# A change to a kernel

A Trainium2 kernel in raw Bass. Each change is traced through the code before it is run; then its result is given, and at the end why.

## The inputs

From the reference program:

~~~python
kernel_name = 'mk_gnn_ffn_d1_gnn_r32_7790d2'
~~~

The reference program's inputs, by name, type and shape:

~~~text
x: float32 [3125, 256]
src: int32 [50000]
dst: int32 [50000]
edge_attr_4: float32 [50000, 4]
edge_attr_8: float32 [50000, 8]
node_vec1: float32 [3125, 1]
L0_gnn_W_sc0: float32 [64, 64]
L0_gnn_W_sc1: float32 [64, 64]
L0_gnn_W_lin1_0: float32 [64, 64]
L0_gnn_W_lin1_1: float32 [64, 64]
L0_gnn_fc_w0: float32 [8, 64]
L0_gnn_fc_w1: float32 [64, 256]
L0_gnn_W_lin2_0: float32 [128, 64]
L0_gnn_W_lin2_1: float32 [128, 64]
L0_ffn_Wr: float32 [256, 8]
L0_ffn_W1s: float32 [256, 1024]
L0_ffn_b1s: float32 [1024]
L0_ffn_W2s: float32 [1024, 256]
L0_ffn_b2s: float32 [256]
L0_ffn_W1p: float32 [8, 256, 1024]
L0_ffn_b1p: float32 [8, 1024]
L0_ffn_W2p: float32 [8, 1024, 256]
L0_ffn_b2p: float32 [8, 256]
~~~

## The kernel

This version passes the check below. Parts that the changes do not touch are left out, as marked.

~~~python
from contextlib import ExitStack
import numpy as np
import concourse.bass as bass
from concourse import mybir
ALU = mybir.AluOpType
ACT = mybir.ActivationFunctionType
F32 = mybir.dt.float32
F32R = mybir.dt.float32r
I32 = mybir.dt.int32
AX_X = mybir.AxisListType.X
P = 128
NODES, FEAT, EDGES = 3125, 256, 50000
MUL, NB, RN, NUM_NEIGH = 64, 8, 64, 16.0
HID, EXPERTS = 1024, 8
EPS = 1e-5
NT = -(-NODES // P)
NPAD = NT * P
GROUP = 5
NG = NT // GROUP
C = 4
# ... lines 21 to 26 left out
ITER = 8
PAIR = 2
TOK = 256
SUB = TOK // P
LEAST = 3
TILES = 2 * NPAD // TOK + 2 + LEAST * (EXPERTS - 2)
PIECES = 8
PLACES = (TILES + 2) * SUB
SLOTS = P * PLACES
KC = FEAT // P
FC = HID // P
SH = GROUP * P
SHH = SH // 2
WW = KC * HID + FC * FEAT
# ... lines 41 to 48 left out
def gnn_moe_kernel(nc, x, src_t, dst_t, dst_w, sh_t, ele_t, z_t, w_sc0, w_sc1, w_l0, w_l1, fc0, fc1, w_20, w_21,
# ... lines 50 to 57 left out
    base_d = dram("base_d", (NPAD, FEAT))
    slots_d = dram("slots_d", (SLOTS, 2), I32)
    with ExitStack() as whole:
        def keep(name, shape, dt=F32):
            return whole.enter_context(nc.sbuf_tensor(name, shape, dt))
# ... lines 63 to 66 left out
        counts_i = keep("counts_i", [1, 2 * EXPERTS + 1], I32)
# ... lines 68 to 70 left out
        raw = keep("x_raw", [P, WW])
# ... lines 72 to 76 left out
        w_in, whi_done, wlo_done = (whole.enter_context(nc.semaphore(n)) for n in ("w_in", "whi_done", "wlo_done"))
        with ExitStack() as graph:
            def gkeep(name, shape, dt=F32):
                return graph.enter_context(nc.sbuf_tensor(name, shape, dt))
            y_sb = gkeep("y_sb", [P, BLOCKS + 2, FEAT])
            zo = gkeep("zo", [P, NT])
            with ExitStack() as edges:
                def ekeep(name, shape, dt=F32):
                    return edges.enter_context(nc.sbuf_tensor(name, shape, dt))
# ... lines 86 to 90 left out
                src_sb = ekeep("src_sb", [P, T, C], I32)
                dst_all = ekeep("dst_all", [P, T, C])
                w0 = ekeep("w0", [2 * NB, P])
                fc_w = ekeep("fc_w", [P, 4, MUL])
                sh_all = ekeep("sh_all", [P, T, C, 4])
# ... lines 96 to 102 stand in the diff
def chain_of(eng, sem):
    done = [0]
    def link(ins):
        done[0] += 1
        ins.then_inc(sem, 1)
        eng.wait_ge(sem, done[0])
    return link
def node_block(nc, v):
    x, z_t, dst_w = v["x"], v["z_t"], v["dst_w"]
    zo, sh_all, base_d, raw = v["zo"], v["sh_all"], v["base_d"], v["raw"]
# ... lines 113 to 117 left out
    assert NG % 2 == 1
    with ExitStack() as ctx:
        def sb(name, shape, dt=F32):
            return ctx.enter_context(nc.sbuf_tensor(name, shape, dt))
        def pb(name):
# ... lines 123 to 128 stand in the diff
        zs = sb("zs", [P, NT])
        wpair = sb("wpair", [P, 2, 4 * MUL])
        stats = sb("stats", [P, GROUP, 6])
        mv = sb("mv", [P, GROUP, 2])
        root = sb("root", [P, GROUP])
        rstd = sb("rstd", [P, GROUP])
        eps = sb("eps", [P, 1])
        warm = sb("warm", [P, 1])
# ... lines 137 to 143 stand in the diff
        again = sb("again", [P, 2])
        dst_i = sb("dst_i", [T, STEP], I32)
        dst_f = sb("dst_f", [T, STEP])
# ... lines 147 to 159 left out
        residue_i = sb("residue_i", [P, T, C], I32)
        psT = [pb(f"node_psT{i}") for i in range(2)]
        psH = [pb(f"node_psH{i}") for i in range(2)]
        z_in, w_in, dst_in, tab_in = sem("z_in"), sem("nw_in"), sem("dst_in"), sem("tab_in")
# ... lines 164 to 172 stand in the diff
        passed = sem("passed")
        x_ready, stats_done, aggr_done, root_done = sem("x_ready"), sem("stats_done"), sem("aggr_done"), sem("root_done")
        rstd_done = sem("rstd_done")
# ... lines 176 to 179 left out
        def _(sp):
            sp.dma_start(z_sb[:], z_t).then_inc(z_in, 16)
            for g in range(NG):
                if g == 1:
# ... lines 184 to 186 left out
                    sp.wait_ge(w_in, 16 * 8)
# ... lines 188 to 212 left out
            for part, half, side, cols, block_w in ((top, 0, 0, top, w_c), (bottom, 0, 0, bottom, w_c),
# ... lines 214 to 216 left out
                sp.dma_start(w_mix[part, half, side, cols], block_w).then_inc(u_w_in, 16)
            sp.dma_start(v["wr"][:], v["w_r"].rearrange("(k p) e -> p k e", p=P)).then_inc(u_w_in, 16)
            sp.dma_start(v["b1_sb"][:].rearrange("p e f -> p (e f)"), v["b1"]).then_inc(u_w_in, 16)
            for g in range(NG):
                sp.wait_ge(based, (g + 1) * GROUP)
                sp.dma_start(base_d.rearrange("(t p) f -> p t f", p=P)[:, GROUP * g:GROUP * (g + 1), :],
# ... lines 223 to 231 stand in the diff
            link(pool.memset(wpair[:], 0.0))
            pool.memset(w_mix[:], 0.0).then_inc(mix_zero, 1)
            pool.sem_inc(wzero, 1)
# ... lines 235 to 249 left out
            def base_of(g):
                for j in range(GROUP):
                    t = g * GROUP + j
                    pool.wait_ge(s_ready, t + 1 + 2)
                    pool.sem_inc(base_go, 1)
# ... lines 255 to 257 left out
                    pool.tensor_tensor(s_row[:, MUL:].rearrange("p (c u) -> p c u", c=3),
                                       s_row[:, MUL:].rearrange("p (c u) -> p c u", c=3),
                                       x_row[:, MUL:].rearrange("p (u c) -> p c u", c=3), ALU.add).then_inc(based, 1)
# ... lines 261 to 263 left out
        def _(dve):
            link = chain_of(dve, dve_step)
            def normalize(g, tile):
# ... lines 267 to 277 left out
                nc.vector.reciprocal(rstd[:], root[:]).then_inc(rstd_done, 1)
                dve.wait_ge(rstd_done, g + 1)
                for j in range(GROUP):
# ... lines 281 to 284 left out
                    nc.vector.tensor_scalar(xn[:, j, MUL:].rearrange("p (c u) -> p u c", c=3),
                                            row[:, MUL:].rearrange("p (u c) -> p u c", c=3),
                                            mv[:, j, 0:1], rstd[:, j:j + 1],
                                            ALU.subtract, ALU.mult).then_inc(xn_ready, 1)
# ... lines 289 to 292 left out
            nc.vector.tensor_scalar(zo[:], z_sb[:], OUT_SCALE, None, ALU.mult).then_inc(zscaled, 1)
# ... lines 294 to 330 left out
        def _(act):
# ... lines 332 to 335 left out
            for pair in range(2):
                for half, (lin, own) in enumerate([(w_l0, w_sc0), (w_l1, w_sc1)] if pair == 0
                                                  else [(w_l1, w_sc1)] * 2):
                    rows = slice(MUL * half, MUL * half + MUL)
                    act.dma_start(wpair[rows, pair, MUL * half:MUL * half + MUL], lin).then_inc(w_in, 16)
                    act.dma_start(wpair[rows, pair, 2 * MUL + MUL * half:3 * MUL + MUL * half], own
                                  ).then_inc(w_in, 16)
            def square_root(g):
                act.wait_ge(aggr_done, g + 1)
                nc.scalar.activation(root[:], mv[:, :, 1], ACT.Sqrt, bias=eps[:]).then_inc(root_done, 1)
            def copy_columns(g, q, j):
# ... lines 347 to 349 left out
                nc.scalar.activation(xT[:, i, :], psT[i][:, 0:FEAT], ACT.Copy).then_inc(xT_ready, 1)
            def copy_rows(h, g, q, j):
# ... lines 352 to 354 left out
                if j == 0:
                    act.wait_ge(h_out[q], 16 * h + 16)
# ... lines 357 to 360 left out
            def group(h, q, more):
# ... lines 362 to 372 left out
                act.dma_start(h_tab.rearrange("(t p) f -> p t f", p=P)[:, at(first, GROUP), :],
                              h_ring[:, q, :, :]).then_inc(h_out[q], 16)
# ... lines 375 to 378 left out
            for q in range(2):
                act.sem_inc(h_out[q], 16)
            copy_columns(0, 0, 0)
            with act.Fori(0, NG // 2) as h:
# ... lines 383 to 392 stand in the diff
            pe.sem_inc(mixed, 2)
            pe.wait_ge(consts, 1)
            pe.wait_ge(pool_step, 5)
            pe.wait_ge(w_in, 16 * 8)
# ... lines 397 to 423 left out
def edge_block(nc, v):
    src_sb, dst_all, w0, fc_w, sh_all = v["src_sb"], v["dst_all"], v["w0"], v["fc_w"], v["sh_all"]
    raw, whi0, wlo0, w_in, iota_row, ident = v["raw"], v["whi0"], v["wlo0"], v["w_in"], v["iota_row"], v["ident"]
    first_node, rounds_i, y_sb = v["first_node"], v["rounds_i"], v["y_sb"]
    block_f, mask, residue = v["block_f"], v["mask"], v["residue"]
    zo, logits, base_d = v["zo"], v["logits"], v["base_d"]
# ... lines 430 to 435 stand in the diff
    CHUNK = 4
    ROOT_STEPS = 12
    CHUNKS = -(-T // CHUNK)
    ITERS = T // ITER
    IN_LOOP = ITERS - 1
    AWAY = 8192
    PIECE = WW // ITER
    MOST = PAIR + 1
    assert T - ITERS * ITER == 2 and PAIR == 2 and CHUNK * 2 == ITER and NT == 2 * ITERS + 1
    with ExitStack() as ctx:
        def sb(name, shape, dt=F32):
            return ctx.enter_context(nc.sbuf_tensor(name, shape, dt))
        def pb(name):
# ... lines 449 to 454 stand in the diff
        window = sb("window", [P, T])
        row_t = sb("row_t", [1, T])
        low_row = sb("low_row", [1, T], I32)
# ... lines 458 to 460 left out
        rows = [wlo0[:, C * FEAT * i:C * FEAT * (i + 1)].bitcast(F32).rearrange("p (c a u) -> p c a u", c=C, a=4)
                for i in range(RING)]
        prod = [sb(f"prod{i}", [P, C, 8, MUL]) for i in range(2)]
        hot = [sb(f"hot{i}", [P, C, SPAN]) for i in range(2)]
        hots = [sb(f"hots{i}", [P, C, 4, SPAN]) for i in range(2)]
# ... lines 466 to 487 stand in the diff
        psU, psO, psX = pb("psU"), pb("psO"), pb("psX")
        psT = [psU, psY[0], psY[1]]
# ... lines 490 to 492 left out
        e_in = [sem(f"ee_in{i}") for i in range(2)]
        row_in = [sem(f"row_in{i}") for i in range(ITER)]
# ... lines 495 to 502 left out
        root_step, scaled, xn_done, x_turned = sem("u_root_step"), sem("u_scaled"), sem("u_xn_done"), sem("u_x_turned")
# ... lines 504 to 507 left out
        u_go = sem("u_go")
        block = ctx.enter_context(nc.Block())
# ... lines 510 to 515 stand in the diff
                steps = T - (CHUNKS - 1) * CHUNK if isinstance(c, int) and c == CHUNKS - 1 else CHUNK
                first_edge = c * (CHUNK * STEP) if isinstance(c, int) else sp.snap(c * (CHUNK * STEP))
                if isinstance(c, int) and c < 2:
                    sp.wait_ge(hid_done, r * T + ITER)
                else:
                    sp.wait_ge(hid_done, r * T + c * CHUNK + CHUNK)
                sp.sem_inc(u_go, 1)
                for half in range(2):
                    sp.dma_start(e_st[b][NB * half:NB * (half + 1), 0:steps, :],
                                 ele_t[:, at(first_edge, steps * STEP)].rearrange(
                                     "b (t h e) -> b t h e", t=steps, h=2)[:, :, half, :]).then_inc(e_in[b], 16)
            def fetch_y(r, k, p):
                first = sp.snap(p * (2 * PAIR)) if not isinstance(p, int) else p * 2 * PAIR
                tile = sp.snap(p * PAIR) if not isinstance(p, int) else p * PAIR
                sp.wait_ge(turned, r * NT + p * PAIR + 1)
                sp.sem_inc(u_go, 1)
                sp.wait_ge(y_done, r * T + k * ITER + 1 + 2)
                sp.sem_inc(u_go, 1)
                sp.dma_start(y_st[:], y_sb[:, at(first, 2 * PAIR), :]).then_inc(y_in, 16)
                sp.wait_ge(xnew_done, r * NT + p * PAIR + 1)
                sp.sem_inc(u_go, 1)
                sp.dma_start(x_st[:], base_d.rearrange("(t p) f -> p t f", p=P)[:, at(tile, PAIR), :]).then_inc(y_in, 16)
            def store_rows(r, p):
                n = parts(p)
# ... lines 540 to 545 stand in the diff
            def rows_stored(r, p):
                sp.wait_ge(rows_out, 32 * (r * (LAST + 1) + p + 1))
                sp.sem_inc(rows_free, 1)
            def store_cols(r, p):
                n = parts(p)
                first = sp.snap(p * (PAIR * P)) if not isinstance(p, int) else p * PAIR * P
                sp.wait_ge(lo_done, r * (LAST + 1) + p + 2)
                sp.sem_inc(u_go, 1)
                for h, part in enumerate((xhi, xlo)):
                    sp.dma_start(xT_d[h, :, :, at(first, n * P)], part[:, :, 0:n * P].bitcast(F32)).then_inc(cols_out, 16)
            def cols_stored(r, p):
                sp.wait_ge(cols_out, 32 * (r * (LAST + 1) + p + 1))
# ... lines 558 to 567 stand in the diff
                fetch_y(r, 1, 0)
                e_load(r, 5, 1)
                with sp.Fori(2, ITERS - 1) as k:
                    fetch_y(r, k, k - 1)
                    e_load(r, k * 2 + 2, 0)
# ... lines 573 to 579 left out
                e_load(r, CHUNKS - 1, 0)
                store_rows(r, k - 2)
                rows_stored(r, k - 2)
                store_cols(r, k - 2)
# ... lines 584 to 589 stand in the diff
                    store_cols(r, p)
# ... lines 591 to 602 stand in the diff
                    for c in range(C):
                        if c == 0:
                            pool.wait_ge(prod_done, (r * T + max(t, RING - 1)) * 2 + 2)
# ... lines 606 to 608 left out
                            pool.wait_ge(prod_done, (r * T + t) * 2 + 3)
                        pool.sem_inc(gather_turn, 1)
                        pool.indirect_dma_start(
# ... lines 612 to 617 stand in the diff
            pool.wait_ge(z_out, 16 * 3)
        @block.scalar
        def _(act):
            R = act.value_load(rounds_i[0:1, 0:1], min_val=1, max_val=BLOCKS + 2)
# ... lines 622 to 634 left out
            def copy_sums(r, t, i=0):
                act.wait_ge(turned, r * NT + t + 1 + 1)
                act.wait_ge(mixed, r * NT + t + 1 - i)
# ... lines 638 to 643 stand in the diff
                    nc.scalar.activation(xn[:, i, 0:MUL], xnew[:, i, 0:MUL], ACT.Identity, bias=shift[:, i:i + 1],
                                         scale=rstd[:, i:i + 1])
                    ins = nc.scalar.activation(xn[:, i, MUL:].rearrange("p (u c) -> p c u", c=3),
                                               xnew[:, i, MUL:].rearrange("p (c u) -> p c u", c=3), ACT.Identity,
                                               bias=shift[:, i:i + 1], scale=rstd[:, i:i + 1])
                ins.then_inc(xn_done, 1)
            def copy_columns(r, p):
                n = parts(p)
                act.wait_ge(x_turned, r * (LAST + 1) + p + 2)
                act.wait_ge(scored, r * (LAST + 1) + p + 1)
                act.wait_ge(lo_done, r * (LAST + 1) + p + 1)
# ... lines 655 to 657 left out
                else:
                    nc.scalar.activation(xT[:, 0, :], psX[:, 0:n * P], ACT.Copy)
                    nc.scalar.activation(xT[:, 1, :], psU[:, 0:n * P], ACT.Copy).then_inc(xT_ready, 1)
                act.wait_ge(xT_ready, r * (LAST + 1) + p + 2)
                act.wait_ge(cols_free, r * (LAST + 1) + p + 1)
                nc.scalar.activation(xhi[:, :, 0:n * P], xT[:, :, 0:n * P], ACT.Copy).then_inc(hi_done, 1)
            def copy_logits(r, p):
                n = parts(p)
                act.wait_ge(scored, r * (LAST + 1) + p + 2)
                first = act.snap(p * PAIR) if not isinstance(p, int) else p * PAIR
                nc.scalar.activation(logits[:, at(first, n), :].rearrange("p t e -> p (t e)"),
                                     psX[:, 0:n * EXPERTS], ACT.Copy).then_inc(logits_out, 1)
            def split(r, i):
                part = slice(PIECE * i, PIECE * (i + 1))
                nc.scalar.activation(whi0[:, part], raw[:, part], ACT.Copy).then_inc(whi_part, 1)
            def turn_of(r, k, q, done=None, at_work=None):
                j = k * ITER + q
                if not (isinstance(j, int) and j + 2 >= T):
# ... lines 676 to 682 stand in the diff
                if done is not None and q == 7:
                    copy_logits(r, done)
                if at_work is not None and q == 4:
                    copy_sums(r, at_work * PAIR)
                if at_work is not None and q == 6:
# ... lines 688 to 694 left out
            with act.Fori(0, R) as r:
# ... lines 696 to 700 left out
                act.wait_ge(w_in, 32)
# ... lines 702 to 718 left out
        def _(dve):
# ... lines 720 to 727 left out
            dve.wait_ge(u_w_in, 16 * 10)
# ... lines 729 to 735 left out
            def products(r, k, j, q):
# ... lines 737 to 739 left out
                dve.wait_ge(row_in[q], 16 * C * (r * USES[q] + k + 1))
# ... lines 741 to 743 left out
                nc.vector.tensor_tensor(out_p[:, :, 3:5, :], w[:, :, 0:2, :],
                                        x[:, :, 0:1, :].to_broadcast([P, C, 2, MUL]), ALU.mult).then_inc(prod_done, 1)
                nc.vector.tensor_tensor(out_p[:, :, 5:8, :], w[:, :, 3:4, :].to_broadcast([P, C, 3, MUL]),
                                        x[:, :, 1:4, :], ALU.mult).then_inc(prod_done, 1)
            def add_y(r, j, p):
# ... lines 749 to 751 left out
                for half in range(2):
                    acc = y_sb[:, at(low + half), :].rearrange("p o f -> p (o f)")
                    ins = nc.vector.scalar_tensor_tensor(out=acc, in0=psY[p][:, 0:FEAT],
                                                         scalar=mask[:, half, at(j)], in1=acc,
                                                         op0=ALU.mult, op1=ALU.add)
                ins.then_inc(y_done, 1)
# ... lines 758 to 765 stand in the diff
                    in1=x_end[:, i, :] if tail else x_st[:, i, :],
                    op0=ALU.mult, op1=ALU.add
                ).then_inc(xnew_done, 1)
                dve.wait_ge(xnew_done, r * NT + t + 2)
                dve.sem_inc(u_go, 1)
                nc.vector.bn_stats(stats[:, i, :], xnew[:, i, :]).then_inc(stats_done, 1)
            def variance(r, p, part):
# ... lines 773 to 779 stand in the diff
                    dve.wait_ge(root_step, rank + count[0])
                def newton(y):
                    step(nc.vector.tensor_tensor(square[:, few], y, y, ALU.mult))
                    step(nc.vector.tensor_tensor(square[:, few], square[:, few], minus[:, few], ALU.mult))
                    step(nc.vector.scalar_tensor_tensor(out=rstd[:, few], in0=square[:, few], scalar=1.5, in1=y,
                                                        op0=ALU.add, op1=ALU.mult))
                if part == 0:
                    dve.wait_ge(stats_done, r * NT + p * PAIR + n)
                    dve.sem_inc(u_go, 1)
                    for i in range(n):
                        ins = nc.vector.bn_aggr(mv[:, i, :], stats[:, i, :])
                    ins.then_inc(aggr_done, 1)
# ... lines 792 to 805 stand in the diff
                dve.sem_inc(u_go, 1)
            def low(r, p):
                n = parts(p)
                dve.wait_ge(hi_done, r * (LAST + 1) + p + 1)
                nc.vector.tensor_tensor(xlo[:, :, 0:n * P], xT[:, :, 0:n * P], xhi[:, :, 0:n * P].bitcast(F32),
                                        ALU.subtract).then_inc(lo_done, 1)
            def turn_of(r, k, q, done=None, at_work=None):
                j = k * ITER + q
                if not (isinstance(j, int) and j < 2):
# ... lines 815 to 829 stand in the diff
                def step(ins):
                    n[0] += 1
                    ins.then_inc(dve_step, 1)
                    dve.wait_ge(dve_step, base + n[0])
                step(nc.vector.tensor_tensor(away[:], dst_all[:], window[:].unsqueeze(2).to_broadcast([P, T, C]),
# ... lines 835 to 851 left out
                with dve.Fori(2, ITERS) as k:
                    for q in range(ITER):
                        turn_of(r, k, q, k - 2, k - 1)
                turn_of(r, ITERS, 0, ITERS - 2)
# ... lines 856 to 868 stand in the diff
            R = pe.value_load(rounds_i[0:1, 0:1], min_val=1, max_val=BLOCKS + 2)
            pe.sem_inc(hid_done, ITER)
            pe.sem_inc(w_done, 2)
# ... lines 872 to 876 left out
            def hidden(r, k, q):
                j, b = k * ITER + q, q // CHUNK
                if q % CHUNK == 0:
                    pe.wait_ge(e_in[b], 32 * (r * ((CHUNKS + 1 - b) // 2) + k + 1))
# ... lines 881 to 883 left out
            def radial(r, j, p):
                pe.wait_ge(silu_done, r * T + j + 1 + 2)
                pe.wait_ge(prod_done, (r * T + j) * 2 + 2 * RING)
                for c in (0, 2, 1, 3):
                    part = slice(MUL * (c // 2), MUL * (c // 2) + MUL)
# ... lines 889 to 906 left out
            def turn(r, t, blocks, i=0):
                pe.wait_ge(yT_ready, r * NT + t + 1 - i)
                pe.sem_inc(u_go, 1)
# ... lines 910 to 915 left out
            def mix(r, t, i=0):
# ... lines 917 to 919 left out
                for half in range(2):
                    cols = o[:, 1:3, :] if half == 0 else o[:, 0::3, :]
                    for side in range(2):
                        for b in range(2):
                            first = FEAT * b + P * half + MUL * side
                            ins = nc.tensor.matmul(cols[MUL * b:MUL * (b + 1)], yT[:, i, first:first + MUL],
                                                   w2[:, half, side, :], start=(side == 0), stop=(side == 1))
# ... lines 927 to 932 stand in the diff
                    for k in range(KC):
                        if n == PAIR:
                            into = psX[:, PAIR * P * k + P * i:PAIR * P * k + P * i + P]
# ... lines 936 to 939 left out
            def score(r, p):
                n = parts(p)
                pe.wait_ge(xT_ready, r * (LAST + 1) + p + 2)
# ... lines 943 to 947 left out
            def turn_of(r, k, q, done=None, at_work=None):
                j = k * ITER + q
                if not (isinstance(j, int) and j + 2 >= T):
                    hidden(r, k + (q + 2) // ITER, (q + 2) % ITER)
# ... lines 952 to 958 stand in the diff
                if at_work is not None and q == 3:
                    pe.wait_ge(y_in, 32 * (r * IN_LOOP + at_work + 1))
                    turn(r, at_work * PAIR, y_st[:, 0:2, :])
                if at_work is not None and q == 5:
# ... lines 963 to 990 left out
def route_steps(nc, v, sb, dve, link, psR, psT):
    logits, pos_i, meta_i, counts_i = v["logits"], v["pos_i"], v["meta_i"], v["counts_i"]
    E = EXPERTS
# ... lines 994 to 1011 left out
    need_f = sb("r_need_f", [P, E])
    ends = [sb(f"r_ends{k}", [P, E]) for k in range(2)]
# ... lines 1014 to 1022 left out
    def shift():
# ... lines 1024 to 1066 left out
    def first_tiles():
        link(nc.vector.tensor_copy(ends[0][:], need[:]))
        at_, d = 0, 1
        while d < E:
            a, b = ends[at_], ends[1 - at_]
            nc.vector.tensor_copy(b[:, 0:d], a[:, 0:d])
# ... lines 1073 to 1079 stand in the diff
    def slots():
        link(nc.vector.tensor_tensor(slot[:], run[:], per_tile[:], ALU.subtract))
        link(nc.vector.tensor_tensor(slot[:], slot[:], rank[:], ALU.add))
        link(nc.vector.scalar_tensor_tensor(out=slot[:], in0=start[:].unsqueeze(1).to_broadcast(TALL),
                                            scalar=float(TOK), in1=slot[:], op0=ALU.mult, op1=ALU.add))
    def place():
        for k in range(2):
            link(nc.vector.tensor_tensor(mine[:], slot[:], hot[k][:], ALU.mult))
            link(nc.vector.tensor_reduce(pos[:, :, k], mine[:], AX_X, ALU.add))
        link(nc.vector.tensor_copy(place_i[:], pos[:]))
        link(nc.vector.tensor_single_scalar(row_i[:], place_i[:], P - 1, ALU.bitwise_and))
        link(nc.vector.tensor_single_scalar(place_i[:], place_i[:], P.bit_length() - 1, ALU.logical_shift_right))
        nc.vector.tensor_copy(row[:], row_i[:])
        link(nc.vector.tensor_copy(pos[:], place_i[:]))
        link(nc.vector.scalar_tensor_tensor(out=pos[:], in0=row[:], scalar=float(PLACES), in1=pos[:],
                                            op0=ALU.mult, op1=ALU.add))
        link(nc.vector.tensor_copy(pos_i[:], pos[:]))
        dve.sem_inc(v["placed"], 1)
    return (shift, softmax, best_value, best_expert, choose, gates, counts, doubling, tiles_needed, first_tiles,
            slots, place, DOUBLINGS)
def load_w1(eng, raw, w1, e, sem):
    eng.dma_start(raw[:, 0:KC * HID].rearrange("p (k f) -> p k f", k=KC),
                  w1[at(e)].rearrange("o (k p) f -> p (o k) f", p=P)).then_inc(sem, 16)
def load_w2(eng, raw, w2, e, sem):
    eng.dma_start(raw[:, KC * HID:].rearrange("p (k f) -> p k f", k=FC),
                  w2[at(e)].rearrange("o (k p) f -> p (o k) f", p=P)).then_inc(sem, 16)
def expert_blocks(nc, v):
    with ExitStack() as ctx:
        def sb(name, shape, dt=F32):
            return ctx.enter_context(nc.sbuf_tensor(name, shape, dt))
# ... lines 1110 to 1115 left out
        o_out, rows_in, index_set, gather_go, w1_in, w2_in = (ctx.enter_context(nc.semaphore(n)) for n in (
# ... lines 1117 to 1134 left out
def shared_block(nc, v):
    raw, whi, wlo, b1_sb, b2_sb = v["raw"], v["whi"], v["wlo"], v["b1_sb"], v["b2_sb"]
    w1, w2, out, xT_d, xnew_d, xn_d, slots_d = (v[k] for k in ("w1", "w2", "out", "xT_d", "xnew_d", "xn_d", "slots_d"))
    pos_i, meta_i, meta_all = v["pos_i"], v["meta_i"], v["meta_all"]
    with ExitStack() as ctx:
        def sb(name, shape, dt=F32):
            return ctx.enter_context(nc.sbuf_tensor(name, shape, dt))
        def pb(name):
            return ctx.enter_context(nc.psum_tensor(name, [P, 512], F32))
        def sem(name):
            return ctx.enter_context(nc.semaphore(name))
        xhi, xlo = v["cols_hi"], v["cols_lo"]
        xnew = sb("s_xnew", [P, GROUP, FEAT])
# ... lines 1148 to 1162 left out
        w_in, whi_done, wlo_done = v["w_in"], v["whi_done"], v["wlo_done"]
# ... lines 1164 to 1175 left out
        WP = WW // (NG - 1)
# ... lines 1177 to 1239 left out
        def _(act):
# ... lines 1241 to 1261 left out
            with act.Fori(0, NG - 1) as h:
                hidden(h)
                act.wait_ge(w_in, 64)
                part = at(h * WP, WP)
# ... lines 1266 to 1270 left out
        def _(dve):
# ... lines 1272 to 1296 left out
            def low_weights(n):
                half = n % 4 * (HID // 4)
                if n < 4:
                    parts = [w[:, 0:KC * HID].rearrange("p (k f) -> p k f", k=KC)[:, :, half:half + HID // 4]
                             for w in (wlo[0], raw, whi[0])]
                else:
                    first = KC * HID + (n - 4) * (FC * FEAT // 4)
                    parts = [w[:, first:first + FC * FEAT // 4] for w in (wlo[0], raw, whi[0])]
# ... lines 1305 to 1348 left out
            with dve.Fori(0, NG - 1) as h:
# ... lines 1350 to 1355 left out
                part = at(h * WP, WP)
# ... lines 1357 to 1363 left out
        def _(pe):
# ... lines 1365 to 1384 left out
            def count():
# ... lines 1386 to 1388 left out
                nc.tensor.matmul(psT[:, 0:NT * EXPERTS], v["ones"][:], flat, start=True, stop=True).then_inc(counted, 1)
# ... lines 1390 to 1401 left out
def gather_rows(nc, pool, v, s):
# ... lines 1403 to 1408 left out
    for m in range(SUB):
        pool.indirect_dma_start(
            out=rows[:, m, :], out_offset=None, in_=v["xn_d"],
            in_offset=bass.IndirectOffsetOnAxis(ap=index[:, m:m + 1], axis=0)).then_inc(v["rows_in"], 16)
def routed_block(nc, v):
    raw, whi, wlo, b1_sb, b2_sb = v["raw"], v["whi"], v["wlo"], v["b1_sb"], v["b2_sb"]
    w1, w2, out, ident, counts_i = (v[k] for k in ("w1", "w2", "out", "ident", "counts_i"))
    rows, meta_all = v["slot_rows"], v["meta_all"]
    with ExitStack() as ctx:
        def sb(name, shape, dt=F32):
            return ctx.enter_context(nc.sbuf_tensor(name, shape, dt))
        def pb(name):
            return ctx.enter_context(nc.psum_tensor(name, [P, 512], F32))
        def sem(name):
            return ctx.enter_context(nc.semaphore(name))
        index = [sb(f"q_index{m}", [P, 1], I32) for m in range(SUB)]
        xhi = sb("q_xhi", [P, 2, KC, TOK], F32R)
        xlo = sb("q_xlo", [P, 2, KC, TOK], F32R)
# ... lines 1427 to 1434 left out
        rows_in, w1_in, w2_in = v["rows_in"], v["w1_in"], v["w2_in"]
# ... lines 1436 to 1443 left out
        def within(value, most=TILES - 1):
            return nc.s_assert_within(value, 0, most, skip_runtime_bounds_check_because=
                                      "the experts' tiles add up to TILES at most")
# ... lines 1447 to 1464 left out
        def _(pool):
            pool.sem_inc(ob_free, 3 * SUB)
            def add(d, m):
                pool.wait_ge(ob_done, d * SUB + m + 1 + 2 * SUB)
                pool.sem_inc(add_go, 1)
                pool.indirect_dma_start(
                    out=out, out_offset=bass.IndirectOffsetOnAxis(ap=index[m][:], axis=0),
                    in_=ob[m][:], in_offset=None, compute_op=ALU.add).then_inc(added, 16)
            def landed(d, m):
                pool.wait_ge(added, (d * SUB + m + 1) * 16)
                pool.sem_inc(ob_free, 1)
# ... lines 1476 to 1483 stand in the diff
            pool.wait_ge(v["o_out"], 16 * NG)
# ... lines 1485 to 1503 stand in the diff
            def columns(s):
                side = act.snap(s % 2)
# ... lines 1506 to 1520 left out
            for e in range(EXPERTS):
                n, first = extent(act, e)
                def split_w2(i, e=e, first=first):
# ... lines 1524 to 1526 left out
                    nc.scalar.activation(piece(whi[(e + 1) % 2], 1, i), piece(raw, 1, i), ACT.Copy).then_inc(w2_hi, 1)
                def split_w1(i, e=e):
                    if i == 0:
                        act.wait_ge(w1_in, 16 * (e + 1))
                    nc.scalar.activation(piece(whi[e % 2], 0, i), piece(raw, 0, i), ACT.Copy).then_inc(w1_hi, 1)
# ... lines 1532 to 1536 left out
        def _(dve):
            dve.sem_inc(hlo_done, FC)
            dve.sem_inc(ob_done, 2 * SUB)
            dve.sem_inc(biased_done, 2 * SUB)
            dve.sem_inc(xlo_done, 1)
            def split_x(s):
                side = dve.snap(s % 2)
                dve.wait_ge(xhi_done, s + 1)
                nc.vector.tensor_tensor(xlo[:, at(side), :, :].rearrange("p o k n -> p (o k n)"), psX[:, 0:KC * TOK],
                                        xhi[:, at(side), :, :].rearrange("p o k n -> p (o k n)").bitcast(F32),
                                        ALU.subtract).then_inc(xlo_done, 1)
# ... lines 1548 to 1554 left out
            def output(s, e):
                side = dve.snap(s % 2)
                done = within(s - 2)
                dve.wait_ge(ob_free, s * SUB + SUB)
                dve.wait_ge(down_done, s + 1)
                for m in range(SUB):
                    nc.vector.tensor_copy(index[m][:], meta_all[:, at(done), m, 0:1].rearrange("p o c -> p (o c)"))
                    nc.vector.tensor_tensor(biased[:, m, :], psB[:, at(side), m, :].rearrange("p o f -> p (o f)"),
                                            b2_sb[:, e + 1, :], ALU.add).then_inc(biased_done, 1)
                for m in range(SUB):
                    dve.wait_ge(biased_done, s * SUB + m + 1)
                    nc.vector.tensor_scalar(ob[m][:], biased[:, m, :],
                                            meta_all[:, at(done), m, 1:2].rearrange("p o c -> p (o c)").bitcast(F32),
                                            None, ALU.mult).then_inc(ob_done, 1)
# ... lines 1569 to 1709 left out
~~~

## The check

Each version is built for the chip and then run in the instruction-level simulator with its race detector on. The run must end, and the outputs must be finite and agree with the reference within bounds. A version can fail by a data race, a semaphore race, a deadlock, NaN or inf, wrong values, a read of memory that it has not written, or a refusal by the build. The simulator fills memory that was never written with NaN and refuses most reads of bytes that still belong to an earlier tile.

## Change 1, to the kernel above

~~~diff
--- before.py
+++ after.py
@@ -96,7 +96,9 @@
                 w_mix = ekeep("u_w2", [P, 2, 2, P])
                 wr = ekeep("u_wr", [P, KC, EXPERTS])
                 x_end = ekeep("u_x_end", [P, PAIR + 1, FEAT])
-                u_w_in, x_end_in = (edges.enter_context(nc.semaphore(n)) for n in ("u_w_in", "u_x_end_in"))
+                u_w_in, x_end_in, base_out = (edges.enter_context(nc.semaphore(n)) for n in (
+                    "u_w_in", "u_x_end_in", "base_out"))
+                h_out = [edges.enter_context(nc.semaphore(f"h_out{i}")) for i in range(2)]
                 node_block(nc, locals())
                 edge_block(nc, locals())
         expert_blocks(nc, locals())
@@ -123,6 +125,7 @@
             return ctx.enter_context(nc.psum_tensor(name, [P, 512], F32))
         def sem(name):
             return ctx.enter_context(nc.semaphore(name))
+        s_sb = sb("s_sb", [P, NT, FEAT])
         x_sb = sb("x_sb", [P, NT, FEAT])
         z_sb = sb("z_sb", [P, NT])
         zi = sb("zi", [P, NT])
@@ -137,7 +140,6 @@
         xn = sb("xn", [P, GROUP, FEAT])
         xT = sb("xT", [P, 2, FEAT])
         h_ring = v["raw"][:, 0:2 * GROUP * FEAT].rearrange("p (q j f) -> p q j f", q=2, j=GROUP)
-        s_sb = sb("s_sb", [P, NT, FEAT])
         limit_i = sb("limit_i", [P, NT // 2 + 1, ITER], I32)
         limit = sb("limit", [P, T])
         early = sb("early", [P, T])
@@ -164,9 +166,9 @@
         fc_in = sem("fc_in")
         x_in = [sem(f"x_in{g}") for g in range(NG)]
         span_out, span_in = sem("span_out"), sem("span_in")
-        h_out = [sem(f"h_out{i}") for i in range(2)]
+        h_out, base_out = v["h_out"], v["base_out"]
         w_mix, u_w_in, mix_zero = v["w_mix"], v["u_w_in"], sem("mix_zero")
-        based, base_out, base_go = sem("based"), sem("base_out"), sem("base_go")
+        based, base_go = sem("based"), sem("base_go")
         consts, wzero, zscaled, fczero = sem("consts"), sem("wzero"), sem("zscaled"), sem("fczero")
         pool_step, dve_step = sem("pool_step"), sem("dve_step")
         span_done = sem("span_done")
@@ -223,9 +225,6 @@
                              s_sb[:, GROUP * g:GROUP * (g + 1), :]).then_inc(base_out, 16)
             sp.wait_ge(fc_in, 16 * 6)
             sp.wait_ge(tab_in, 48)
-            sp.wait_ge(base_out, 16 * NG)
-            sp.dma_start(v["x_end"][:], base_d.rearrange("(t p) f -> p t f", p=P)[:, NT - PAIR - 1:, :]
-                         ).then_inc(v["x_end_in"], 16)
         @block.gpsimd
         def _(pool):
             link = chain_of(pool, pool_step)
@@ -383,10 +382,6 @@
                 for q in range(2):
                     group(h, q, True)
             group(NG // 2, 0, False)
-            act.wait_ge(h_out[0], 16 * (NG // 2 + 2))
-            act.wait_ge(h_out[1], 16 * (NG // 2 + 1))
-            load_w1(act, raw, v["w1"], 0, v["w_in"])
-            load_w2(act, raw, v["w2"], 0, v["w_in"])
         @block.tensor
         def _(pe):
             pe.sem_inc(turned, GROUP)
@@ -430,6 +425,7 @@
     h_tab, ele_t, slots_d, out = v["h_tab"], v["ele_t"], v["slots_d"], v["out"]
     xnew_d, xn_d, xT_d = v["xnew_d"], v["xn_d"], v["xT_d"]
     w2, wr, x_end, u_w_in, x_end_in = v["w_mix"], v["wr"], v["x_end"], v["u_w_in"], v["x_end_in"]
+    h_out, base_out = v["h_out"], v["base_out"]
     PART = STEP // 2
     RING = 4
     USES = [-(-(T - i) // ITER) for i in range(ITER)]
@@ -449,6 +445,22 @@
             return ctx.enter_context(nc.psum_tensor(name, [P, 512], F32))
         def sem(name):
             return ctx.enter_context(nc.semaphore(name))
+        y_st = sb("u_y", [P, 2 * PAIR, FEAT])
+        x_st = sb("u_x", [P, PAIR, FEAT])
+        yT = sb("u_yT", [P, MOST, 2 * FEAT])
+        xnew_all = sb("u_xnew", [P, PAIR + MOST, FEAT])
+        stats = sb("u_stats", [P, MOST, 6])
+        mv = sb("u_mv", [P, MOST, 2])
+        rstd = sb("u_rstd", [P, MOST])
+        shift = sb("u_shift", [P, MOST])
+        var = sb("u_var", [P, MOST])
+        minus = sb("u_minus", [P, MOST])
+        guess = sb("u_guess", [P, MOST], I32)
+        square = sb("u_square", [P, MOST])
+        xn_all = sb("u_xn", [P, PAIR + MOST, FEAT])
+        xT = sb("u_xT", [P, KC, MOST * P])
+        xhi = sb("u_xhi", [P, KC, MOST * P], F32R)
+        xlo = sb("u_xlo", [P, KC, MOST * P], F32R)
         key = sb("key", [P, T, C])
         away = sb("away", [P, T, C])
         away_i = sb("away_i", [P, T, C], I32)
@@ -466,22 +478,6 @@
         blank = sb("blank", [P, FEAT])
         empty = sb("empty", [P, PLACES, 2], I32)
         warm = sb("e_warm", [P, 1])
-        y_st = sb("u_y", [P, 2 * PAIR, FEAT])
-        x_st = sb("u_x", [P, PAIR, FEAT])
-        yT = sb("u_yT", [P, MOST, 2 * FEAT])
-        xnew = sb("u_xnew", [P, MOST, FEAT])
-        stats = sb("u_stats", [P, MOST, 6])
-        mv = sb("u_mv", [P, MOST, 2])
-        rstd = sb("u_rstd", [P, MOST])
-        shift = sb("u_shift", [P, MOST])
-        var = sb("u_var", [P, MOST])
-        minus = sb("u_minus", [P, MOST])
-        guess = sb("u_guess", [P, MOST], I32)
-        square = sb("u_square", [P, MOST])
-        xn = sb("u_xn", [P, MOST, FEAT])
-        xT = sb("u_xT", [P, KC, MOST * P])
-        xhi = sb("u_xhi", [P, KC, MOST * P], F32R)
-        xlo = sb("u_xlo", [P, KC, MOST * P], F32R)
         psE = pb("psE")
         psW = ctx.enter_context(nc.psum_tensor("psW", [P, C, 4, MUL], F32))
         psY = [pb(f"psY{i}") for i in range(2)]
@@ -510,6 +506,9 @@
         LAST = ITERS - 1
         def parts(p):
             return MOST if isinstance(p, int) and p == LAST else PAIR
+        def place(p):
+            base = PAIR if isinstance(p, int) and p == LAST else 0
+            return xnew_all[:, base:base + parts(p), :], xn_all[:, base:base + parts(p), :]
         @block.sync
         def _(sp):
             def e_load(r, c, b):
@@ -540,6 +539,7 @@
                 first = sp.snap(p * PAIR) if not isinstance(p, int) else p * PAIR
                 sp.wait_ge(xn_done, r * (LAST + 1) + p + 1)
                 sp.sem_inc(u_go, 1)
+                xnew, xn = place(p)
                 for src, dst in ((xnew, xnew_d), (xn, xn_d)):
                     sp.dma_start(dst[0:NPAD, :].rearrange("(t p) f -> p t f", p=P)[:, at(first, n), :], src[:, 0:n, :]
                                  ).then_inc(rows_out, 16)
@@ -558,10 +558,17 @@
                 sp.sem_inc(cols_free, 1)
             sp.sem_inc(rows_free, 1)
             sp.sem_inc(cols_free, 1)
+            e_load(0, 0, 0)
+            e_load(0, 1, 1)
             R = sp.value_load(rounds_i[0:1, 0:1], min_val=1, max_val=BLOCKS + 2)
+            sp.wait_ge(h_out[0], 16 * (NG // 2 + 2))
+            sp.wait_ge(h_out[1], 16 * (NG // 2 + 1))
+            sp.wait_ge(base_out, 16 * NG)
+            sp.wait_ge(row_in[2], 16 * C)
+            load_w1(sp, raw, v["w1"], 0, w_in)
+            load_w2(sp, raw, v["w2"], 0, w_in)
+            sp.dma_start(x_end[:], base_d.rearrange("(t p) f -> p t f", p=P)[:, NT - MOST:, :]).then_inc(x_end_in, 16)
             with sp.Fori(0, R) as r:
-                e_load(r, 0, 0)
-                e_load(r, 1, 1)
                 e_load(r, 2, 0)
                 e_load(r, 3, 1)
                 e_load(r, 4, 0)
@@ -584,6 +591,8 @@
                 cols_stored(r, k - 2)
                 for h, part in enumerate((v["cols_hi"], v["cols_lo"])):
                     sp.dma_start(part[:].bitcast(F32), xT_d[h, :, :, 0:SH]).then_inc(cols_in, 16)
+                e_load(r + 1, 0, 0)
+                e_load(r + 1, 1, 1)
                 for p in range(ITERS - 2, LAST + 1):
                     store_rows(r, p)
                     rows_stored(r, p)
@@ -591,12 +600,15 @@
                     cols_stored(r, p)
                 sp.wait_ge(cols_in, r * 32 + 32)
                 sp.sem_inc(u_go, 1)
+                for c in range(2):
+                    loads = (CHUNKS + 1 - c) // 2
+                    sp.wait_ge(e_in[c], 32 * (r * loads + loads + 1))
+                    sp.sem_inc(u_go, 1)
         @block.gpsimd
         def _(pool):
             link = chain_of(pool, pool_step)
-            link(pool.memset(blank[:], 0.0))
-            link(pool.memset(empty[:], 0))
-            link(pool.iota(empty[:, :, 0], [[0, PLACES]], base=NPAD, channel_multiplier=1))
+            pool.wait_ge(h_out[0], 16 * (NG // 2 + 2))
+            pool.wait_ge(h_out[1], 16 * (NG // 2 + 1))
             R = pool.value_load(rounds_i[0:1, 0:1], min_val=1, max_val=BLOCKS + 2)
             with pool.Fori(0, R) as r:
                 for t in range(T):
@@ -612,6 +624,9 @@
                             out=rows[t % RING][:, c, :, :].rearrange("p a u -> p (a u)"), out_offset=None, in_=h_tab,
                             in_offset=bass.IndirectOffsetOnAxis(ap=src_sb[:, t, c:c + 1], axis=0),
                         ).then_inc(row_in[t % ITER], 16)
+            link(pool.memset(blank[:], 0.0))
+            link(pool.memset(empty[:], 0))
+            link(pool.iota(empty[:, :, 0], [[0, PLACES]], base=NPAD, channel_multiplier=1))
             for dst in (out, xn_d):
                 pool.dma_start(dst[NPAD:NPAD + P, :], blank[:]).then_inc(z_out, 16)
             pool.dma_start(slots_d.rearrange("(p n) c -> p n c", p=P), empty[:]).then_inc(z_out, 16)
@@ -638,6 +653,7 @@
                 nc.scalar.activation(yT[:, i, :], psT[i][:], ACT.Copy).then_inc(yT_ready, 1)
             def normalize(r, p):
                 n = parts(p)
+                xnew, xn = place(p)
                 act.wait_ge(scaled, r * (LAST + 1) + p + 1)
                 act.wait_ge(x_turned, r * (LAST + 1) + p + 1)
                 for i in range(n):
@@ -676,7 +692,7 @@
                     silu(r, j + 2, q % 2)
                 if not (isinstance(j, int) and j + 1 >= T):
                     scale_hot(r, j + 1, (q + 1) % 2)
-                if done is not None and q == 3:
+                if done is not None and q == 4:
                     normalize(r, done)
                 if done is not None and q == 5:
                     copy_columns(r, done)
@@ -758,8 +774,9 @@
             def graph_result(r, p, i):
                 t = p * PAIR + i
                 tail = isinstance(p, int) and p == LAST
+                xnew, xn = place(p)
                 dve.wait_ge(mixed, r * NT + t + 2)
-                if i == 0:
+                if i == 0 and not tail:
                     dve.wait_ge(rows_free, r * (LAST + 1) + p + 1)
                 nc.vector.scalar_tensor_tensor(
                     out=xnew[:, i, :], in0=psM[i if tail else 0], scalar=zo[:, at(t)],
@@ -773,7 +790,7 @@
                 n = parts(p)
                 few = slice(0, n)
                 rank = (r * (LAST + 1) + p) * ROOT_STEPS
-                count = [0 if part == 0 else 6]
+                count = [(0, 1, 8)[part]]
                 def step(ins):
                     count[0] += 1
                     ins.then_inc(root_step, 1)
@@ -792,14 +809,18 @@
                     dve.wait_ge(aggr_done, r * (LAST + 1) + p + 1)
                     dve.sem_inc(u_go, 1)
                     step(nc.vector.tensor_scalar(var[:, few], mv[:, few, 1], EPS, None, ALU.add))
+                elif part == 1:
                     nc.vector.tensor_scalar(minus[:, few], var[:, few], -0.5, None, ALU.mult)
                     step(nc.vector.tensor_single_scalar(guess[:, few], var[:, few].bitcast(I32), 1,
                                                         ALU.logical_shift_right))
                     step(nc.vector.tensor_scalar(guess[:, few], guess[:, few], -1.0, float(0x5F3759DF),
                                                  ALU.mult, ALU.add))
                     newton(guess[:, few].bitcast(F32))
+                    step(nc.vector.tensor_tensor(square[:, few], rstd[:, few], rstd[:, few], ALU.mult))
+                    step(nc.vector.tensor_tensor(square[:, few], square[:, few], minus[:, few], ALU.mult))
                 else:
-                    newton(rstd[:, few])
+                    step(nc.vector.scalar_tensor_tensor(out=rstd[:, few], in0=square[:, few], scalar=1.5,
+                                                        in1=rstd[:, few], op0=ALU.add, op1=ALU.mult))
                     newton(rstd[:, few])
                     nc.vector.scalar_tensor_tensor(out=shift[:, few], in0=mv[:, few, 0], scalar=-1.0, in1=rstd[:, few],
                                                    op0=ALU.mult, op1=ALU.mult).then_inc(scaled, 1)
@@ -815,15 +836,15 @@
                     add_y(r, j - 2, q % 2)
                 if not (isinstance(j, int) and j + 1 >= T):
                     one_hot(r, j + 1, (q + 1) % 2)
-                if done is not None and q == 0:
+                if done is not None and q == 1:
                     graph_result(r, done, 1)
-                if done is not None and q in (1, 2):
-                    variance(r, done, q - 1)
+                if done is not None and q in (2, 3, 4):
+                    variance(r, done, q - 2)
+                if at_work is not None and q == 7:
+                    graph_result(r, at_work, 0)
                 products(r, k, j, q)
                 if done is not None and q == 7:
                     low(r, done)
-                if at_work is not None and q == 6:
-                    graph_result(r, at_work, 0)
             with dve.Fori(0, R) as r:
                 base = setup_links + r * 10
                 n = [0]
@@ -856,13 +877,16 @@
                 turn_of(r, ITERS, 1, ITERS - 2)
                 add_y(r, T - 2, 0)
                 add_y(r, T - 1, 1)
-                variance(r, ITERS - 2, 1)
+                for part in range(3):
+                    variance(r, ITERS - 2, part)
                 dve.wait_ge(x_end_in, 16)
                 for i in range(MOST):
                     graph_result(r, LAST, i)
+                dve.wait_ge(xn_done, r * (LAST + 1) + LAST)
+                dve.sem_inc(u_go, 1)
+                for part in range(3):
+                    variance(r, LAST, part)
                 low(r, ITERS - 2)
-                variance(r, LAST, 0)
-                variance(r, LAST, 1)
                 low(r, LAST)
         @block.tensor
         def _(pe):
@@ -927,6 +951,7 @@
                 ins.then_inc(mixed, 1)
             def turn_x(r, p):
                 n = parts(p)
+                xnew, xn = place(p)
                 pe.wait_ge(xn_done, r * (LAST + 1) + p + 1)
                 pe.wait_ge(logits_out, r * (LAST + 1) + p + 1)
                 for i in range(n):
@@ -952,7 +977,7 @@
                 if not (isinstance(j, int) and j + 1 >= T):
                     radial(r, j + 1, (q + 1) % 2)
                 segment(r, j, q % 2)
-                if done is not None and q == 4:
+                if done is not None and q == 5:
                     turn_x(r, done)
                 if done is not None and q == 6:
                     score(r, done)
@@ -1073,7 +1098,7 @@
             link(nc.vector.tensor_tensor(b[:, d:], a[:, d:], a[:, 0:E - d], ALU.add))
             at_, d = 1 - at_, 2 * d
         link(nc.vector.tensor_tensor(start[:], ends[at_][:], need[:], ALU.subtract))
-        link(nc.vector.tensor_scalar(need_f[0:1, 0:1], ends[at_][0:1, E - 1:E], 2.0, None, ALU.subtract))
+        link(nc.vector.tensor_scalar(need_f[0:1, 0:1], ends[at_][0:1, E - 1:E], 3.0, None, ALU.subtract))
         nc.vector.tensor_copy(counts_i[:, 2 * E:2 * E + 1], need_f[0:1, 0:1])
         nc.vector.tensor_copy(counts_i[:, 0:E], need[0:1, :])
         link(nc.vector.tensor_copy(counts_i[:, E:2 * E], start[0:1, :]))
@@ -1476,8 +1501,8 @@
             def rows_of(s):
                 pool.wait_ge(turned, s)
                 gather_rows(nc, pool, v, s)
-            all_but_two = pool.value_load(counts_i[0:1, 2 * EXPERTS:2 * EXPERTS + 1], min_val=LEAST * EXPERTS - 2,
-                                          max_val=TILES - 2)
+            all_but_three = pool.value_load(counts_i[0:1, 2 * EXPERTS:2 * EXPERTS + 1], min_val=LEAST * EXPERTS - 3,
+                                            max_val=TILES - 3)
             for s in range(1, 4):
                 rows_of(s)
             rows_of(4)
@@ -1485,19 +1510,19 @@
             add(0, 0)
             landed(0, 0)
             add(0, 1)
-            with pool.Fori(1, all_but_two) as d:
+            with pool.Fori(1, all_but_three) as d:
+                rows_of(within(d + 4, TILES + 1))
                 landed(d - 1, 1)
-                rows_of(within(d + 4, TILES + 1))
                 add(d, 0)
                 landed(d, 0)
                 add(d, 1)
-            for d in range(2):
-                landed(all_but_two + (d - 1), 1)
-                add(all_but_two + d, 0)
-                landed(all_but_two + d, 0)
-                add(all_but_two + d, 1)
-            landed(all_but_two + 1, 1)
-            pool.wait_ge(rows_in, (all_but_two + 4) * SUB * 16)
+            for d in range(3):
+                landed(all_but_three + (d - 1), 1)
+                add(all_but_three + d, 0)
+                landed(all_but_three + d, 0)
+                add(all_but_three + d, 1)
+            landed(all_but_three + 2, 1)
+            pool.wait_ge(rows_in, (all_but_three + 4) * SUB * 16)
         @block.scalar
         def _(act):
             act.sem_inc(gelu_done, 4)
~~~

### Trace

1. The diff, hunk by hunk.
   - `h_out` and `base_out` move from the node block to the scope of `edges`.
   - `s_sb` becomes the node block's first printed `sb`.
   - The node block's last waits on `base_out` and `h_out`, its `x_end` load, `load_w1` and `load_w2` go away.
   - The `u_*` tensors become the edge block's first. `xnew` and `xn` grow to five tiles with `place(p)`.
   - SP gets early e loads, the moved waits and loads, e loads for `r + 1`, and end-of-round waits.
   - Pool waits `h_out` itself. Its memsets move behind the gather loop.
   - ACT `normalize` goes q 3 to 4, and PE `turn_x` q 4 to 5.
   - DVE `graph_result` and `variance` are rescheduled, with three parts. The tail drops `rows_free` and gains an `xn_done` wait.
   - Routed Pool: `all_but_three`, with `rows_of` before `landed`.

2. Numbers. NT = 25, NG = 5, and NT == 2*ITERS+1 gives ITERS = 12. T = 98, CHUNKS = 25, LAST = 11, MOST = 3.

3. Do in-flight node DMAs still own bytes that the edge block overwrites? `base_out` DMAs read `s_sb`, which has 25*256*4 = 25600 bytes per partition. The new leading tensors are y_st 4096, x_st 2048, yT 6144, xnew_all 5120, about 168 of small ones, and xn_all 5120, which makes 22696 in sizes alone. xT (3072) brings the sum of sizes to 25768, and xhi and xlo bring it to about 31900. So `key`, `away`, `hot` and `e_st` lie past `s_sb`. Within its range are only u_* buffers. `y_st` and `x_st` are filled by SP after `sp.wait_ge(base_out, 16 * NG)`. yT follows `turned`, which follows `y_in`. xnew follows `mixed`, xn follows `scaled`, and xT follows `x_turned`. All descend from that wait.

4. h_ring lies in `raw`. `load_w1(sp, raw, ...)` follows waits of 16*4 on h_out[0] (seed 16 plus three DMAs = 64) and 16*3 on h_out[1] (16 plus two = 48). Both are exact totals. The gathers read `h_tab`, and Pool waits for the same totals before its loop. `base_d` is read by `fetch_y` and by the `x_end` load, both behind `base_out`. DVE still has `dve.wait_ge(x_end_in, 16)`. `w_in` still gets 32 for `act.wait_ge(w_in, 32)`.

5. Can `sp.wait_ge(row_in[2], 16 * C)` hang? It needs four gathers of t = 2. Pool's printed waits there are at most (3)*2+2 = 8 on `prod_done`. PE's radial wait (2*RING plus two per step) points to a seed of 8. With that seed these waits need no products, and e chunks 0 and 1 are already requested. Round 10's increments to row_in[2] come after DVE has waited for 64, so 64 means exactly t = 2.

6. e loads. e_in[0] gets 13 loads a round and e_in[1] gets 12. After round r there are (r+1)*13+1 and (r+1)*12+1, matching `32 * (r * loads + loads + 1)`. `e_load(r + 1, 0, 0)` waits hid_done at (r+1)*98+8. With the seed of 8 that is every hidden step of round r, so e_st[0] (steps 96 and 97) is free and PE has passed its last e_in wait. No two loads share a semaphore unconsumed. The surplus load of the last round is waited for. It reads the same columns of `ele_t`, so it stays in bounds.

7. `place`. Normal p uses tiles 0..1 and LAST uses 2..4. The tail no longer waits `rows_free`. Who protects 2..4 in the next round? `graph_result(r+1, 0, 0)` waits rows_free at (r+1)*12+1, which with the seed of 1 is all twelve stores of round r. That closes xnew. xn follows through `scaled`.

8. Tail statistics. `variance(10, 0..2)` runs first, and bn_aggr is waited through `aggr_done` before the tail's bn_stats overwrites `stats`. `normalize(10)` on ACT reads rstd and shift, and `variance(LAST, 1)` rewrites rstd. The new wait is `xn_done >= r*12+11`, exactly the increment of normalize(10). It needs `scaled` at r*12+11, already given, and x_turned of p = 9. There is no cycle. `low(10)` was already behind the tail results. Pair 10's second tile comes at turn (12, 1), before the three parts.

9. Newton counts. Part 0 has 1 step. Part 1 starts at 1 with 2+3+2 = 7 steps and ends at 8. Part 2 starts at 8 with 1+3 and ends at 12 = ROOT_STEPS. The arithmetic splits the second iteration at its third operation, with square waited for in between. The values are the same.

10. Schedule of a middle k. DVE q4 finishes `scaled` before its products, and ACT q4 normalizes. PE q5 turns x after segment, and ACT q5 copies columns. PE q6 scores, and DVE q7 does low. Is DVE's q7 `graph_result(at_work, 0)` before products circular? It waits `mixed` from PE q5, and rows_free for pair k-2, whose xn_done came at ACT q4. PE q5 needs products up to 5 only. `fetch_y` waits y_done for add_y(8k), which is DVE q2, later than the q1 result, so the moved xnew_done does not bind. The lines of PE's second mix are left out. At q6 or q7 it would need only DVE work reachable by then.

11. Pool's memsets now precede only their own DMAs. The chain count stays in order, and `z_out` is still waited for at 48.

12. Routed block, with N tiles. Fori 1..N-4 gathers 5..N, so with 0..4 there are N+1 gathers, matching the final wait `(all_but_three + 4) * SUB * 16`. Adds cover 0, 1..N-4 and N-3..N-1, and the last `landed` is N-1. The old version also fetched N+1. Does PE need it? The old rows_of(N+1) waited `turned` at N+1, and PE's code is left out. The min of 21 equals 24-3.

13. `rows_of(d + 4)` now precedes `landed(d - 1, 1)`. Output of tile d waits ob_free at 2d+6, so with the seed of 6 it needs that landed. A cycle would exist if `turned` d+4 depended on output of d. psB has two sides, and turning depends on psX being split. The printed lines show no such dependence, but the PE order is left out, so this stays a residual risk.

14. Space. xnew and xn add 4096 bytes a partition. The full sum cannot be formed.

15. Weighing. No fault is found in the printed lines. The riskiest new access is the u_* area over `s_sb` while base DMAs may still read it, closed by `sp.wait_ge(base_out, 16 * NG)`. What remains is the routed Pool reorder and its shortened gather count, either of which would show as a hang. The forecast is a pass.

Verdict before the run: it passes the check (chance of passing: 79 in 100).

### Result

The version passed the check. It also gave the right result on a Trainium2 chip.

## Why change 1 passed

A near version failed with a data race:

~~~text
RaceCondition: Single-core race (core 0)
WRITE(u_rstd) without proper synchronization with prior op READ(u_rstd) which is Activation instruction #1866, but this WRITE is only synchronized with Activation instructions through #1864.
Prior Instruction I-5524 : ACT Activation out=[dt.float32@u_xn_set+64:[[1280, 128], [1, 3], [3, 64]]] in=[dt.float32@u_xnew_set+64:[[1280, 128], [1, 192]], dt.float32@u_shift_set:[[3, 128], [1, 1]], dt.float32@u_rstd_set:[[3, 128], [1, 1]], 0] func=ActivationFunctionType.Identity 
[cut]
~~~

From that version to this one:

~~~diff
--- before.py
+++ after.py
@@ -592,4 +592,6 @@
                 for h, part in enumerate((v["cols_hi"], v["cols_lo"])):
                     sp.dma_start(part[:].bitcast(F32), xT_d[h, :, :, 0:SH]).then_inc(cols_in, 16)
+                e_load(r + 1, 0, 0)
+                e_load(r + 1, 1, 1)
                 for p in range(ITERS - 2, LAST + 1):
                     store_rows(r, p)
@@ -600,6 +602,6 @@
                 sp.sem_inc(u_go, 1)
                 for c in range(2):
-                    e_load(r + 1, c, c)
-                    sp.wait_ge(e_in[c], 32 * (r * ((CHUNKS + 1 - c) // 2) + (CHUNKS + 1 - c) // 2 + 1))
+                    loads = (CHUNKS + 1 - c) // 2
+                    sp.wait_ge(e_in[c], 32 * (r * loads + loads + 1))
                     sp.sem_inc(u_go, 1)
         @block.gpsimd
@@ -881,4 +883,6 @@
                 for i in range(MOST):
                     graph_result(r, LAST, i)
+                dve.wait_ge(xn_done, r * (LAST + 1) + LAST)
+                dve.sem_inc(u_go, 1)
                 for part in range(3):
                     variance(r, LAST, part)
~~~

The weakest place is the tail on DVE. `variance(r, LAST, part)` rewrites `rstd` and `shift`, one set of columns shared by all pairs, while ACT's `normalize` of pair 10 reads them as `scale` and `bias`.

In the kernel before the change, `low(r, ITERS - 2)` stood ahead of `variance(r, LAST, 0)`. Its `hi_done` wait comes after `copy_columns`, which ACT issues after that `normalize`. The change moves `low` behind the tail's variance, so that cover is gone.

`dve.wait_ge(xn_done, r * (LAST + 1) + LAST)` replaces it. It waits for r*12+11, the increment on the last activation of pair 10's `normalize`.

The near version lacks this line. Its message names a write of `u_rstd` against ACT #1866, an Identity activation reading `u_rstd_set` and `u_shift_set`, with sync only through #1864. Its output at `u_xn_set+64` is tile 0 of the five-tile tensor, so it belongs to a normal pair, likely pair 10. The moved `e_load` calls touch neither buffer.

The rule, from the message and the code: a DVE write needs a wait that covers ACT's last read. The skill pages agree that engines are ordered only through semaphores.

The trace in hindsight. The forecast was right. Step 8 decided it: it names the rewrite of `rstd`, the read by pair 10's `normalize`, and the wait at r*12+11. It does not say that `low(10)` gave this order before the change.

One false step. Step 5 says "Round 10's increments to row_in[2]"; these are the increments of gather t = 10, in the same round, since 10 % 8 = 2.

Steps 5 and 8 use seeds of `prod_done` and `x_turned` that are left out, while the seeds of steps 6 and 7 are printed; steps 10, 12 and 13 rest partly on unprinted PE and ACT lines. The pass, with the right chip result, settles the routed Pool reorder, the one gather fewer and the space doubt for this input.

To carry over. When a block that waits on another engine is moved behind a rewrite of small shared buffers, find which read its wait was covering and check that some remaining wait counts up to that reader's last instruction.
